# A change to a kernel

A Trainium2 kernel in raw Bass. Each change is traced through the code before it is run; then its result is given, and at the end why.

## The inputs

The reference program's inputs, by name, type and shape:

~~~text
x: float32 [8, 128, 512]
itok_B_0_7: int32 [8]
itok_B_2_6: int32 [8]
itok_B_0_23: int32 [8]
itok_Bx16_0_63: int32 [8, 16]
itok_B_207_1644: int32 [8]
L0_cond_W: float32 [512, 512]
L0_cond_Wr: float32 [8, 512]
L0_cond_A: float32 [8, 16, 512]
L0_cond_B: float32 [8, 512, 16]
L1_cond_W_gate: float32 [1376, 512]
L1_cond_W_up: float32 [1376, 512]
L1_cond_W_down: float32 [512, 1376]
L1_cond_A_gate: float32 [1, 16, 16, 512]
L1_cond_B_gate: float32 [1, 16, 1376, 16]
L1_cond_A_up: float32 [1, 16, 16, 512]
L1_cond_B_up: float32 [1, 16, 1376, 16]
L1_cond_A_down: float32 [1, 16, 16, 1376]
L1_cond_B_down: float32 [1, 16, 512, 16]
L2_cond_W: float32 [512, 512]
L2_cond_b: float32 [512]
L2_cond_lora_As: float32 [32, 512, 16]
L2_cond_lora_Bs: float32 [32, 16, 512]
L3_cond_Wq: float32 [4096, 512]
L3_cond_Wk: float32 [1024, 512]
L3_cond_Wv: float32 [1024, 512]
L3_cond_Wo: float32 [512, 4096]
L3_cond_q_norm_w: float32 [128]
L3_cond_k_norm_w: float32 [128]
L3_cond_k_cache: float32 [64, 32, 8, 128]
L3_cond_v_cache: float32 [64, 32, 8, 128]
~~~

## The kernel

This version passes the check below. Parts that the changes do not touch are left out, as marked.

~~~python
import concourse.bass as bass
from concourse import mybir
from contextlib import ExitStack
import numpy as np
P = 128
NB, T, D = 8, 128, 512
NT = NB * T
C = D // P
HALF = 512
E, R = 8, 16
F = 1376
FC = (F + P - 1) // P
FR = F - (FC - 1) * P
FG = F // R
HQ, HK, DH = 32, 8, 128
REP = HQ // HK
PAGES, PSIZE, NPP = 64, 32, 16
L = NPP * PSIZE
KC = L // P
KEYS = L + T
NGP = HK // 2
UNITS = 2 * NB
EPS = 1e-6
SCALE = 1.0 / float(np.sqrt(DH))
NEG = -1e30
TWO_PI = 2.0 * np.pi
ROUND = 1.5 * 2.0 ** 23
# ... lines 28 to 30 left out
K_ID, K_BM, K_IO, K_E, K_FR, K_P, K_END = 0, 128, 136, 648, 656, 720, 721
def constants():
    k = np.zeros((P, K_END), np.float32)
    k[:, K_ID:K_BM] = np.eye(P)
    k[:, K_BM:K_IO] = np.arange(P)[:, None] // R == np.arange(NB)[None]
    k[:, K_IO:K_E] = np.arange(L)[None]
    k[:, K_E:K_FR] = np.arange(E)[None]
    k[:, K_FR:K_P] = (np.float32(1.0) / np.power(np.float32(10000.0), np.arange(0, DH, 2, dtype=np.float32) / np.float32(DH)))[None]
    k[:, K_P] = np.arange(P)
    return k
fp32, i32, u32 = mybir.dt.float32, mybir.dt.int32, mybir.dt.uint32
ALU = mybir.AluOpType
ACT = mybir.ActivationFunctionType
AX = mybir.AxisListType
def build(nc, a, out):
    with ExitStack() as ctx:
        def sb(name, shape, dt=fp32):
            return ctx.enter_context(nc.sbuf_tensor(name, shape, dt))
        const = sb("const", [P, K_END])
        xT = sb("xT", [P, C, NT])
        ints = sb("ints", [P, 2, NB], i32)
        q_w = sb("q_w", [P, DH])
        k_w = sb("k_w", [P, DH])
        banks = ctx.enter_context(nc.psum_tensor("banks", [P, 8, 512], fp32))
        layers012(nc, a, const, xT, ints, q_w, k_w, banks)
        attention(nc, a, out, const, xT, ints, q_w, k_w, banks)
def layers012(nc, a, const, xT_b, ints, q_w, k_w, banks):
    ident = const[:, K_ID:K_BM]
    blockmask = const[:, K_BM:K_IO]
    def bank(n):
        return banks[:, n, :]
    with ExitStack() as part1:
        ctx = part1
        def sb(name, shape, dt=fp32, stack=ctx):
            return stack.enter_context(nc.sbuf_tensor(name, shape, dt))
        def sem(name):
            return ctx.enter_context(nc.semaphore(name))
        xT_a = sb("xT_a", [P, C, NT], stack=part1)
        RAW = 8
# ... lines 70 to 121 left out
        def rows(src, n, m=P):
            return src[n * P:n * P + m, :]
        def blockwise(dst, n, m=P):
            return dst[:, :, n * P:n * P + m]
# ... lines 126 to 145 left out
        def fr(n):
            return P if n < FC - 1 else FR
# ... lines 148 to 200 left out
        AD_TAIL = [g for g, (k, n) in enumerate(groups) if k == "ad" and 4 * n + 4 > FC - 1][0]
        GATHERED = 16 * (6 * NB + 2 * NB)
        block = ctx.enter_context(nc.Block())
        @block.sync
        def _(sp):
            sp.dma_start(const[:, :], a["shape_constants"]).then_inc(consts_in, 16)
            for k, g in sorted(ring_groups.items()):
                if k >= RAW:
                    prev = ring_groups[k - RAW]
                    sp.wait_ge(tr_filled[prev % 2], prev // 2 + 1)
                dst, src = load_of(g)
                sp.dma_start(dst, src).then_inc(raw_in[k % RAW], 16)
        @block.gpsimd
        def _(pool):
# ... lines 215 to 220 left out
            for b in range(NB):
                k = pool.value_load(idx[0:1, b:b + 1], min_val=0, max_val=15)
                rb = slice(R * b, R * b + R)
                def row(name):
                    return a[name][0][bass.ds(k, 1)].rearrange("o r d -> (o r) d")
                pool.dma_start(ag_raw[rb, :], row("L1_cond_A_gate")).then_inc(gath_in, 16)
                pool.dma_start(au_raw[rb, :], row("L1_cond_A_up")).then_inc(gath_in, 16)
# ... lines 228 to 236 left out
            for b in range(NB):
                k = pool.value_load(idx2[0:1, b:b + 1], min_val=0, max_val=31)
                pool.dma_start(a2T[:, :, R * b:R * b + R], a["L2_cond_lora_As"][bass.ds(k, 1)].rearrange("o (c p) r -> p (o c) r", p=P)).then_inc(gath_in, 16)
                pool.dma_start(b2R[R * b:R * b + R, :], a["L2_cond_lora_Bs"][bass.ds(k, 1)].rearrange("o r d -> (o r) d")).then_inc(gath_in, 16)
            pool.wait_ge(gath_in, GATHERED)
            pool.tensor_copy(bd_sorted, bd_raw.rearrange("p b s r -> p s b r"))
# ... lines 243 to 264 left out
            def all_copied(g):
                pe.wait_ge(tr_evac[0], (g + 1) // 2)
                pe.wait_ge(tr_evac[1], g // 2)
            def linear(wT, blocks, lhs_rank, x_of, rank_of, half):
                for n in range(C):
                    k = done["lin"]
                    if k >= 2:
                        pe.wait_ge(lin_evac, k - 1)
                    dst = bank(6 + k % 2)
                    for c, m in enumerate(blocks):
                        pe.matmul(dst, wT[0:m, c, n * P:(n + 1) * P], x_of(c, m, half), start=(c == 0), stop=False)
                    pe.matmul(dst, lhs_rank[:, n * P:(n + 1) * P], rank_of(half), start=False, stop=True).then_inc(lin_filled, 1)
                    done["lin"] += 1
            def rank_products(pairs, x, half):
                for n, w in enumerate(pairs):
                    for c in range(C):
                        last = pe.matmul(bank(2 + n), w[:, c, :], x[:, c, half * HALF:(half + 1) * HALF], start=(c == 0), stop=(c == C - 1))
                last.then_inc(rank_filled, 1)
# ... lines 283 to 337 left out
        def copy_out(eng, g):
            _, dst, src = transposes_of(g)
            eng.wait_ge(tr_filled[g % 2], g // 2 + 1)
            f = nc.scalar.copy if g % 2 == 0 else nc.vector.tensor_copy
            if g == AD_TAIL:
                f(dst, src)
                n = FC - 1
                dst, src = adT[0:FR, n, :], banks[0:FR, g % 2, (n % 4) * P:(n % 4 + 1) * P]
            f(dst, src).then_inc(tr_evac[g % 2], 1)
# ... lines 347 to 366 left out
            def link(ins):
                steps[0] += 1
                ins.then_inc(dve_step, 1)
                dve.wait_ge(dve_step, steps[0])
# ... lines 371 to 375 left out
            def per_tile(col):
                return col.to_broadcast([P, NB, E])
            link(nc.vector.tensor_tensor(rt[:, 1, :, :], e_index, per_tile(rt[:, 5, :, 0:1]), ALU.is_equal))
            dve.wait_ge(router_in, 1)
            link(nc.vector.scalar_tensor_tensor(logit[:, :, :], rt[:, 1, :, :], 5.0,
                                                bank(4)[:, 0:NB * E].rearrange("p (t e) -> p t e", t=NB), ALU.mult, ALU.add))
            for t in range(NB):
                last = nc.vector.max(top[:, t, :], logit[:, t, :])
            link(last)
            for t in range(NB):
                last = nc.vector.max_index(topi[:, t, :], top[:, t, :], logit[:, t, :])
            link(last)
            link(nc.vector.tensor_copy(rt[:, 5, :, 0:2], topi[:, :, 0:2]))
            nc.vector.tensor_tensor(rt[:, 0, :, 0], top[:, :, 1], top[:, :, 0], ALU.subtract).then_inc(router_d, 1)
            dve.wait_ge(router_exp, 1)
            link(nc.vector.tensor_scalar(rt[:, 0, :, 2], rt[:, 0, :, 1], 1.0, None, ALU.add))
            link(nc.vector.reciprocal(rt[:, 0, :, 3], rt[:, 0, :, 2]))
            link(nc.vector.tensor_tensor(rt[:, 0, :, 4], rt[:, 0, :, 1], rt[:, 0, :, 3], ALU.mult))
            for k in range(2):
                link(nc.vector.tensor_tensor(rt[:, 1 + k, :, :], e_index, per_tile(rt[:, 5, :, k:k + 1]), ALU.is_equal))
                link(nc.vector.tensor_tensor(rt[:, 3 + k, :, :], rt[:, 1 + k, :, :], per_tile(rt[:, 0, :, 3 + k:4 + k]), ALU.mult))
            link(nc.vector.tensor_tensor(rt[:, 1, :, :], rt[:, 3, :, :], rt[:, 4, :, :], ALU.add))
            nc.vector.tensor_copy(gate16.rearrange("p t e r -> p (t e) r"),
                                  rt[:, 1, :, :].rearrange("p t (e o) -> p (t e) o", o=1).to_broadcast([P, NB * E, R])).then_inc(gates_ready, 1)
            dve.wait_ge(rank_filled, 1)
            dve.wait_ge(gateT_evac, 1)
            nc.vector.tensor_tensor(rank_act[:, 0, 0:HALF], bank(2), xT_b[:, 0, 0:HALF], ALU.mult)
            nc.vector.tensor_tensor(rank_act[:, 0, HALF:], bank(3), xT_b[:, 0, HALF:], ALU.mult).then_inc(rank_evac, 1)
            for g in range(END0 + 1 - END0 % 2, END1, 2):
                copy_out(dve, g)
            def block_of(x, k):
                return x[:, k % C, (k // C % 2) * HALF:(k // C % 2 + 1) * HALF]
            def residual(k, dst, src):
                dve.wait_ge(lin_filled, k + 1)
                nc.vector.tensor_tensor(block_of(dst, k), bank(6 + k % 2), block_of(src, k), ALU.add).then_inc(lin_evac, 1)
            def own_rows(srcs, half, scale, n_rank):
                dve.wait_ge(rank_filled, n_rank)
                for k, src in enumerate(srcs):
                    for b in range(HALF // T):
                        t = half * HALF + b * T
                        last = nc.vector.tensor_scalar(rank_act[:, k, t:t + T], src[:, b * T:(b + 1) * T],
                                                       blockmask[:, t // T:t // T + 1], scale, ALU.mult, ALU.mult)
                last.then_inc(rank_evac, 1)
            for k in range(2 * C):
                residual(k, xT_b, xT_a)
            n_rank = 1
            n = 0
            for half in range(2):
                n_rank += 1
                own_rows([bank(2), bank(3)], half, 0.5, n_rank)
                for fc in range(FC):
                    m = fr(fc)
                    dve.wait_ge(silu_done, n + 1)
                    nc.vector.tensor_tensor(act_T[0:m, fc, :], silu[0:m, n % 2, :], bank(3 + 2 * (n % 2))[0:m, :], ALU.mult).then_inc(gu_evac, 1)
                    n += 1
                n_rank += 1
                own_rows([bank(2)], half, 0.5, n_rank)
                for k in range((2 + half) * C, (3 + half) * C):
                    residual(k, xT_a, xT_b)
            for half in range(2):
                n_rank += 1
                own_rows([bank(2)], half, 2.0, n_rank)
                for k in range((4 + half) * C, (5 + half) * C):
                    dve.wait_ge(lin_filled, k + 1)
                    nc.vector.scalar_tensor_tensor(block_of(xT_b, k), bank(6 + k % 2), bias2[:, k % C:k % C + 1], block_of(xT_a, k),
                                                   ALU.add, ALU.add).then_inc(lin_evac, 1)
def attention(nc, a, out, const, xT, ints, q_w, k_w, banks):
    ident = const[:, K_ID:K_BM]
    key_index = const[:, K_IO:K_E]
    def bank(n):
        return banks[:, n, :]
    QKV, OUT, SNEW = bank(0), bank(2), bank(5)
    flat01 = banks[:, 0:2, :].rearrange("p n c -> p (n c)")
    QK5 = flat01[:, 0:5 * DH].rearrange("p (h d) -> p h d", h=5)
    KV = bank(1)[:, 0:2 * DH]
    VN = bank(1)[:, DH:2 * DH]
    KTN = bank(1)[:, 2 * DH:3 * DH]
    with ExitStack() as ctx:
        def sb(name, shape, dt=fp32):
            return ctx.enter_context(nc.sbuf_tensor(name, shape, dt))
        acc = sb("acc", [P, NB, D])
        lens = sb("lens", [P, NB])
        pages = sb("pages", [1, NB * NPP], i32)
        tabs = sb("tabs", [P, NB, 4, DH])
        ang = sb("ang", [P, 4, NB * DH // 2])
        wq_raw = sb("wq_raw", [P, 8, D])
        wkv_raw = sb("wkv_raw", [P, 4, D])
        wo_raw = sb("wo_raw", [P, C, 2 * REP * DH])
        wqT = sb("wqT", [P, C, 2 * REP * DH])
        wkvT = sb("wkvT", [P, C, 2, 2 * DH])
        woT = sb("woT", [P, 2 * REP, D])
        xb = sb("xb", [P, C, T])
        tab = sb("tab", [P, 4, DH])
        len_b = sb("len_b", [P, 1])
        k_raw = sb("k_raw", [P, KC, 2, DH])
        v_raw = sb("v_raw", [P, KC, 2, DH])
        mask = sb("mask", [P, L])
        sq = sb("sq", [P, 5, DH])
        ss = sb("ss", [P, 3, 5])
        half_power = sb("half_power", [P, 5])
        qn = sb("qn", [P, 5, DH])
        rope_a = sb("rope_a", [P, 5, DH])
        rope_b = sb("rope_b", [P, 5, DH])
        qr = sb("qr", [P, 5, DH])
        qT = [sb(f"qT{s}", [P, REP, T]) for s in range(2)]
        kT = [sb(f"kT{s}", [P, KEYS]) for s in range(2)]
        v_new = [sb(f"v_new{s}", [P, DH]) for s in range(2)]
        probs = [sb(f"probs{s}", [P, REP, KEYS]) for s in range(2)]
        stat = sb("stat", [P, 2, 4, REP])
        sums = sb("sums", [P, 2, 4, REP])
        pT = [sb(f"pT{s}", [P, REP, T]) for s in range(2)]
        inv_rows = sb("inv_rows", [P, REP, DH])
        invT = sb("invT", [P, REP, T])
        oT = sb("oT", [P, REP, T])
        per_unit = {}
        def sem(name, n=0):
            s = ctx.enter_context(nc.semaphore(name))
            if n:
                per_unit[name] = (s, n)
            return s
        pages_in, tabs_ready, ang_ready, sin_ready = sem("pages_in"), sem("tabs_ready"), sem("ang_ready"), sem("sin_ready")
        x_filled, x_evac = [sem("x_filled0"), sem("x_filled1")], [sem("x_evac0"), sem("x_evac1")]
        w_in = sem("w_in")
        wt_filled, wt_evac = [sem("wt_filled0"), sem("wt_filled1")], [sem("wt_evac0"), sem("wt_evac1")]
        row_in, k_in, v_in = sem("row_in"), sem("k_in"), sem("v_in")
        step = sem("step")
        pstep = sem("pstep")
        out_stored = sem("out_stored")
        proj_filled = sem("proj_filled", 1)
        squared = sem("squared", 1)
        ms_ready = sem("ms_ready", 1)
        inv_rms = sem("inv_rms", 1)
        qn_ready = sem("qn_ready", 1)
        roped = sem("roped", 1)
        ktc_filled, ktc_evac = sem("ktc_filled", 1), sem("ktc_evac", 1)
        qt_filled, qt_evac = sem("qt_filled", 1), sem("qt_evac", 1)
        ktn_filled, ktn_evac = sem("ktn_filled", 1), sem("ktn_evac", 1)
        snew_filled = sem("snew_filled", 1)
        s_filled = sem("s_filled", REP)
        masked = sem("masked", REP)
        nmax_ready = sem("nmax_ready", REP)
        exp_done = sem("exp_done", REP)
        pt_filled = [sem(f"pt_filled{c}", 1) for c in range(KC + 1)]
        pt_evac = [sem(f"pt_evac{c}", 1) for c in range(KC + 1)]
        pv_done = sem("pv_done", KC + 1)
        inv_ready = sem("inv_ready", 1)
        inv_filled, inv_evac = sem("inv_filled", 1), sem("inv_evac", 1)
        o_ready = sem("o_ready", 1)
        out_filled, out_evac = sem("out_filled", 1), sem("out_evac", 1)
        newmax, total, summed = sem("newmax", 1), sem("total", 2), sem("summed", 1)
        mask_ready = sem("mask_ready")
        count = {s.name: n for s, n in per_unit.values()}
        def wait(eng, s, u, n=None):
            k = count[s.name]
            eng.wait_ge(s, (u + 2) * k + (k if n is None else n))
        def before_first(eng, sems):
            for s in sems:
                eng.sem_inc(s, 2 * count[s.name])
        def row_count(u, n):
            return (u + 2) * (n // 2)
        def loops(eng, prepare, front, scores, tail, both, last_both):
            with eng.Fori(0, NGP) as g:
                prepare(g)
                u0 = g * UNITS
                front(u0, 0, 0, True)
                scores(u0, 0, 0)
                front(u0 + 1, 1, 0, False)
                with eng.Fori(0, NB - 1) as b:
                    u = u0 + 2 * b
                    both(u + 1, 1, b)
                    both(u + 2, 0, b + 1)
                last_both(u0 + UNITS - 1, 1, NB - 1)
                tail(u0 + UNITS - 1, 1, NB - 1, True)
        def weights_place(n):
            if n < 8:
                return wqT[:, :, n * P:(n + 1) * P]
            if n < 12:
                j, k = (n - 8) % 2, (n - 8) // 2
                return wkvT[:, :, j, k * DH:(k + 1) * DH]
            return woT[:, (n % 2) * REP:(n % 2 + 1) * REP, (n - 12) // 2 * P:((n - 12) // 2 + 1) * P]
        def pt_slot_free(eng, u, c):
            wait(eng, pv_done, u - 1) if c < 2 else wait(eng, pv_done, u, c - 1)
        block = ctx.enter_context(nc.Block())
        @block.sync
        def _(sp):
            sp.dma_start(pages[:, :], a["itok_Bx16_0_63"].rearrange("(o b) n -> o (b n)", o=1)).then_inc(pages_in, 16)
            sp.wait_ge(pages_in, 16)
            sp.wait_ge(tabs_ready, 2)
            wq = a["L3_cond_Wq"].rearrange("(g n p) d -> g p n d", g=NGP, p=P)
            wk = a["L3_cond_Wk"].rearrange("(g n p) d -> g p n d", g=NGP, p=P)
            wv = a["L3_cond_Wv"].rearrange("(g n p) d -> g p n d", g=NGP, p=P)
            wo = a["L3_cond_Wo"].rearrange("(o p) (g k) -> g p o k", p=P, g=NGP)
            def one(w, g):
                return w[bass.ds(g, 1)].rearrange("o p n d -> (o p) n d")
            with sp.Fori(0, NGP) as g:
                for par in range(2):
                    sp.wait_ge(wt_filled[par], g * 10 + 1)
                sp.dma_start(wq_raw[:, :, :], one(wq, g)).then_inc(w_in, 16)
                sp.dma_start(wkv_raw[:, 0:2, :], one(wk, g)).then_inc(w_in, 16)
                sp.dma_start(wkv_raw[:, 2:4, :], one(wv, g)).then_inc(w_in, 16)
                sp.dma_start(wo_raw[:, :, :], one(wo, g)).then_inc(w_in, 16)
                with sp.Fori(0, NB) as b:
                    u = g * UNITS + 2 * b
                    wait(sp, proj_filled, u - 1)
                    sp.dma_start(xb[:, :, :], xT[:, :, bass.ds(b * T, T)]).then_inc(row_in, 16)
                    wait(sp, roped, u - 1)
                    sp.dma_start(tab[:, :, :], tabs[:, bass.ds(b, 1), :, :].rearrange("p o k d -> p (o k) d")).then_inc(row_in, 16)
                    wait(sp, masked, u - 1)
                    sp.dma_start(len_b[:, :], lens[:, bass.ds(b, 1)]).then_inc(row_in, 16)
                    wait(sp, ktc_filled, u - 1)
                    for n in range(NPP):
                        page = sp.value_load(pages[0:1, bass.ds(b * NPP + n, 1)], min_val=0, max_val=PAGES - 1)
                        sp.dma_start(k_raw[PSIZE * (n % 4):PSIZE * (n % 4 + 1), n // 4, :, :],
                                     a["L3_cond_k_cache"][bass.ds(page, 1), :, bass.ds(2 * g, 2), :].rearrange("o s h d -> (o s) h d")).then_inc(k_in, 16)
                    wait(sp, pv_done, u - 1)
                    for n in range(NPP):
                        page = sp.value_load(pages[0:1, bass.ds(b * NPP + n, 1)], min_val=0, max_val=PAGES - 1)
                        sp.dma_start(v_raw[PSIZE * (n % 4):PSIZE * (n % 4 + 1), n // 4, :, :],
                                     a["L3_cond_v_cache"][bass.ds(page, 1), :, bass.ds(2 * g, 2), :].rearrange("o s h d -> (o s) h d")).then_inc(v_in, 16)
            wait(sp, out_evac, NGP * UNITS - 1)
            sp.dma_start(out.rearrange("b t d -> t b d"), acc[:, :, :]).then_inc(out_stored, 16)
            sp.wait_ge(out_stored, 16)
        @block.tensor
        def _(pe):
            before_first(pe, [proj_filled, ktc_filled, qt_filled, ktn_filled, snew_filled, s_filled, *pt_filled, pv_done, inv_filled, out_filled])
            for s in wt_filled:
                pe.sem_inc(s, 1)
            for t in range(NB):
                if t >= 2:
                    pe.wait_ge(x_evac[t % 2], t // 2)
                for c in range(C):
                    last = pe.transpose(bank(6 + t % 2)[:, c * P:(c + 1) * P], xT[:, c, t * T:(t + 1) * T], ident)
                last.then_inc(x_filled[t % 2], 1)
            pe.wait_ge(x_evac[0], NB // 2)
            pe.wait_ge(x_evac[1], NB // 2)
            def prepare(g):
                pe.wait_ge(w_in, (g + 1) * 64)
                for n in range(20):
                    dst = bank(6 + n % 2)
                    if n < 2:
                        wait(pe, (pt_evac[KC], inv_evac)[n], g * UNITS - 1)
                    else:
                        pe.wait_ge(wt_evac[n % 2], g * 10 + n // 2)
                    for c in range(C):
                        if n < 8:
                            src = wq_raw[:, n, c * P:(c + 1) * P]
                        elif n < 12:
                            src = wkv_raw[:, n - 8, c * P:(c + 1) * P]
                        else:
                            src = wo_raw[:, (n - 12) // 2, ((n % 2) * C + c) * P:((n % 2) * C + c + 1) * P]
                        last = pe.transpose(dst[:, c * P:(c + 1) * P], src, ident)
                    last.then_inc(wt_filled[n % 2], 1)
                pe.wait_ge(wt_evac[0], (g + 1) * 10)
                pe.wait_ge(wt_evac[1], (g + 1) * 10)
            def project(u, j, b, first):
                if j == 0:
                    pe.wait_ge(row_in, row_count(u, 48))
                wait(pe, ktn_evac, u - 1)
                for c in range(C):
                    pe.matmul(QKV, xb[:, c, :], wqT[:, c, j * REP * DH:(j + 1) * REP * DH], start=(c == 0), stop=(c == C - 1))
                for c in range(C):
                    last = pe.matmul(KV, xb[:, c, :], wkvT[:, c, j, :], start=(c == 0), stop=(c == C - 1))
                last.then_inc(proj_filled, 1)
            def cached_keys(u, j, b):
                if j == 0:
                    pe.wait_ge(k_in, row_count(u, 16 * NPP))
                wait(pe, pt_evac[KC], u - 2)
                for c in range(KC):
                    last = pe.transpose(bank(6)[:, c * P:(c + 1) * P], k_raw[:, c, j, :], ident)
                last.then_inc(ktc_filled, 1)
            def queries(u):
                wait(pe, roped, u)
                wait(pe, inv_evac, u - 2)
                for h in range(REP):
                    last = pe.transpose(bank(7)[:, h * T:(h + 1) * T], qr[:, h, :], ident)
                last.then_inc(qt_filled, 1)
                wait(pe, qn_ready, u)
                pe.transpose(KTN, qr[:, REP, :], ident).then_inc(ktn_filled, 1)
            def front(u, j, b, first):
                project(u, j, b, first)
                cached_keys(u, j, b)
                queries(u)
            def scores(u, s, b):
                q, k = qT[s], kT[s]
                wait(pe, qt_evac, u)
                wait(pe, ktn_evac, u)
                wait(pe, ktc_evac, u)
                wait(pe, exp_done, u - 1)
                for h in range(REP):
                    last = pe.matmul(SNEW[:, h * T:(h + 1) * T], q[:, h, :], k[:, L:KEYS], start=True, stop=True)
                last.then_inc(snew_filled, 1)
                for h in range(REP):
                    if h < 2:
                        wait(pe, masked, u - 1, h + 3)
                    else:
                        wait(pe, masked, u, h - 1)
                    pe.matmul(bank(3 + h % 2), q[:, h, :], k[:, 0:L], start=True, stop=True).then_inc(s_filled, 1)
            def values(u, j, c):
                wait(pe, pt_evac[c], u)
                if c == 0:
                    wait(pe, out_evac, u - 1)
                v = v_raw[:, c, j, :] if c < KC else v_new[j][:, :]
                pe.matmul(OUT, v, pT[c % 2][:, :, :].rearrange("p h t -> p (h t)"), start=(c == 0), stop=(c == KC)).then_inc(pv_done, 1)
            def attend(u, j, last_unit):
                wait(pe, exp_done, u)
                if j == 0:
                    pe.wait_ge(v_in, row_count(u, 16 * NPP))
                for c in range(KC + 1):
                    if c == 0:
                        wait(pe, pt_evac[KC], u - 1) if last_unit else wait(pe, ktc_evac, u + 1)
                    elif c == 1:
                        wait(pe, inv_evac, u - 1) if last_unit else wait(pe, qt_evac, u + 1)
                    else:
                        wait(pe, pt_evac[c - 2], u)
                    for h in range(REP):
                        last = pe.transpose(bank(6 + c % 2)[:, h * T:(h + 1) * T], probs[j][:, h, c * P:(c + 1) * P], ident)
                    last.then_inc(pt_filled[c], 1)
                    if c >= 1:
                        values(u, j, c - 1)
                wait(pe, inv_ready, u)
                wait(pe, pt_evac[KC - 1], u)
                for h in range(REP):
                    last = pe.transpose(bank(7)[:, h * T:(h + 1) * T], inv_rows[:, h, :], ident)
                last.then_inc(inv_filled, 1)
                values(u, j, KC)
            def project_out(u, j):
                wait(pe, o_ready, u)
                for h in range(REP):
                    last = pe.matmul(OUT, oT[:, h, :], woT[:, j * REP + h, :], start=(h == 0), stop=(h == REP - 1))
                last.then_inc(out_filled, 1)
            def tail(u, j, b, last_unit):
                attend(u, j, last_unit)
                project_out(u, j)
            def both(u, j, b):
                scores(u, j, b)
                attend(u - 1, 1 - j, False)
                project(u + 1, 1 - j, b, False)
                cached_keys(u + 1, 1 - j, b)
                project_out(u - 1, 1 - j)
                queries(u + 1)
            def last_both(u, j, b):
                scores(u, j, b)
                tail(u - 1, 1 - j, b, True)
            loops(pe, prepare, front, scores, tail, both, last_both)
        @block.scalar
        def _(act):
            before_first(act, [squared, ktc_evac, exp_done, pt_evac[0], pt_evac[2], pt_evac[4]])
            act.wait_ge(ang_ready, 1)
            nc.scalar.activation(ang[:, 0:2, :], ang[:, 0:2, :], ACT.Sin).then_inc(sin_ready, 1)
            for t in range(0, NB, 2):
                act.wait_ge(x_filled[0], t // 2 + 1)
                nc.scalar.copy(acc[:, t, :], bank(6)).then_inc(x_evac[0], 1)
            def prepare(g):
                for n in range(0, 20, 2):
                    act.wait_ge(wt_filled[0], g * 10 + n // 2 + 2)
                    nc.scalar.copy(weights_place(n), bank(6).rearrange("p (c t) -> p c t", c=C)).then_inc(wt_evac[0], 1)
            def squares(u, j):
                wait(act, proj_filled, u)
                wait(act, pv_done, u - 2)
                nc.scalar.copy(v_new[j][:, :], VN)
                wait(act, ms_ready, u - 1)
                nc.scalar.activation(sq[:, :, :], QK5, ACT.Square).then_inc(squared, 1)
            def cached_keys(u, j):
                wait(act, ktc_filled, u)
                wait(act, s_filled, u - 2)
                nc.scalar.copy(kT[j][:, 0:L], bank(6)).then_inc(ktc_evac, 1)
            def exps(u, s, h):
                wait(act, nmax_ready, u, h + 1)
                p = probs[s]
                nc.scalar.activation(p[:, h, 0:L], p[:, h, 0:L], ACT.Exp, bias=stat[:, s, 2, h:h + 1], scale=SCALE,
                                     accum_out=sums[:, s, 0, h:h + 1])
                nc.scalar.activation(p[:, h, L:KEYS], SNEW[:, h * T:(h + 1) * T], ACT.Exp, bias=stat[:, s, 2, h:h + 1], scale=SCALE,
                                     accum_out=sums[:, s, 1, h:h + 1]).then_inc(exp_done, 1)
            def probs_out(u, c):
                wait(act, pt_filled[c], u)
                pt_slot_free(act, u, c)
                nc.scalar.copy(pT[c % 2][:, :, :].rearrange("p h t -> p (h t)"), bank(6)).then_inc(pt_evac[c], 1)
            def front(u, j, b, first):
                squares(u, j)
                cached_keys(u, j)
            def scores(u, s, b):
                for h in range(REP):
                    exps(u, s, h)
            def tail(u, j, b, last_unit):
                for c in (0, 2, 4):
                    probs_out(u, c)
            def last_both(u, j, b):
                exps(u, j, 0)
                exps(u, j, 1)
                probs_out(u - 1, 0)
                exps(u, j, 2)
                probs_out(u - 1, 2)
                exps(u, j, 3)
                probs_out(u - 1, 4)
            def both(u, j, b):
                last_both(u, j, b)
                squares(u + 1, 1 - j)
                cached_keys(u + 1, 1 - j)
            loops(act, prepare, front, scores, tail, both, last_both)
        @block.gpsimd
        def _(pool):
            before_first(pool, [inv_rms, roped])
            pool.memset(half_power[:, :], -0.5).then_inc(pstep, 1)
            pool.wait_ge(pstep, 1)
            def front(u, j, b, first):
                if j == 0:
                    pool.wait_ge(row_in, row_count(u, 48))
                wait(pool, ms_ready, u)
                wait(pool, qn_ready, u - 1)
                nc.gpsimd.tensor_tensor(ss[:, 2, :], ss[:, 1, :], half_power[:, :], ALU.pow).then_inc(inv_rms, 1)
                wait(pool, qn_ready, u)
                h = DH // 2
                nc.gpsimd.tensor_tensor(rope_a[:, 0:REP, :], qn[:, 0:REP, :], tab[:, 0:1, :].to_broadcast([P, REP, DH]), ALU.mult)
                nc.gpsimd.tensor_tensor(rope_a[:, REP, :], qn[:, REP, :], tab[:, 1, :], ALU.mult)
                for lo, of in ((0, h), (h, 0)):
                    nc.gpsimd.tensor_tensor(rope_b[:, 0:REP, lo:lo + h], qn[:, 0:REP, of:of + h], tab[:, 2:3, lo:lo + h].to_broadcast([P, REP, h]), ALU.mult)
                    last = nc.gpsimd.tensor_tensor(rope_b[:, REP, lo:lo + h], qn[:, REP, of:of + h], tab[:, 3, lo:lo + h], ALU.mult)
                last.then_inc(pstep, 1)
                pool.wait_ge(pstep, u + 2)
                wait(pool, ktn_filled, u - 1)
                nc.gpsimd.tensor_tensor(qr[:, :, :], rope_a[:, :, :], rope_b[:, :, :], ALU.add).then_inc(roped, 1)
            def nothing(*_):
                pass
            def both(u, j, b):
                front(u + 1, 1 - j, b, False)
            loops(pool, nothing, front, nothing, nothing, both, nothing)
        @block.vector
        def _(dve):
            before_first(dve, [ms_ready, qn_ready, qt_evac, ktn_evac, masked, nmax_ready, pt_evac[1], pt_evac[3], inv_ready, inv_evac, o_ready, out_evac, newmax, total, summed])
            n = [0]
            def link(ins):
                n[0] += 1
                ins.then_inc(step, 1)
                dve.wait_ge(step, n[0])
            link(nc.vector.tensor_copy(lens[:, :], ints[:, 1, :]))
            pos = ang[:, 3, 0:NB]
            link(nc.vector.tensor_scalar(pos, lens[:, :], const[:, K_P:K_P + 1], None, ALU.add))
            f = ang[:, 2, :].rearrange("p (b i) -> p b i", b=NB)
            link(nc.vector.tensor_tensor(f, pos.rearrange("p (b o) -> p b o", o=1).to_broadcast([P, NB, DH // 2]),
                                         const[:, K_FR:K_P].rearrange("p (o i) -> p o i", o=1).to_broadcast([P, NB, DH // 2]), ALU.mult))
            for k, shift in ((0, 0.0), (1, 0.25)):
                turns, r = ang[:, 3, :], ang[:, k, :]
                link(nc.vector.tensor_scalar(turns, ang[:, 2, :], 1.0 / TWO_PI, shift, ALU.mult, ALU.add))
                link(nc.vector.tensor_scalar(turns, turns, ROUND, None, ALU.add))
                link(nc.vector.tensor_scalar(turns, turns, -ROUND, None, ALU.add))
                link(nc.vector.scalar_tensor_tensor(r, turns, -C1, ang[:, 2, :], ALU.mult, ALU.add))
                link(nc.vector.scalar_tensor_tensor(r, turns, -C2, r, ALU.mult, ALU.add))
                link(nc.vector.scalar_tensor_tensor(r, turns, -C3, r, ALU.mult, ALU.add))
                link(nc.vector.tensor_scalar(r, r, TWO_PI * shift, None, ALU.add))
                last = nc.vector.tensor_scalar(r, r, 3.1415925, -3.1415925, ALU.min, ALU.max)
                if k == 0:
                    link(last)
            last.then_inc(ang_ready, 1)
            dve.wait_ge(sin_ready, 1)
            h = DH // 2
            def rows_of(x, lo):
                return x[:, lo:lo + h].rearrange("p (o i) -> p o i", o=1).to_broadcast([P, NB, h])
            sin, cos = (ang[:, k, :].rearrange("p (b i) -> p b i", b=NB) for k in range(2))
            for k, w in enumerate((q_w, k_w)):
                nc.vector.tensor_tensor(tabs[:, :, k, 0:h], cos, rows_of(w, 0), ALU.mult)
                nc.vector.tensor_tensor(tabs[:, :, k, h:DH], cos, rows_of(w, h), ALU.mult)
                nc.vector.scalar_tensor_tensor(tabs[:, :, 2 + k, 0:h], sin, -1.0, rows_of(w, h), ALU.mult, ALU.mult)
                nc.vector.tensor_tensor(tabs[:, :, 2 + k, h:DH], sin, rows_of(w, 0), ALU.mult).then_inc(tabs_ready, 1)
            for t in range(1, NB, 2):
                dve.wait_ge(x_filled[1], t // 2 + 1)
                nc.vector.tensor_copy(acc[:, t, :], bank(7)).then_inc(x_evac[1], 1)
            def prepare(g):
                for m in range(1, 20, 2):
                    dve.wait_ge(wt_filled[1], g * 10 + m // 2 + 2)
                    nc.vector.tensor_copy(weights_place(m), bank(7).rearrange("p (c t) -> p c t", c=C)).then_inc(wt_evac[1], 1)
            def row_mask(u):
                dve.wait_ge(row_in, row_count(u, 48))
                nc.vector.tensor_scalar(mask[:, :], key_index, len_b[:, 0:1], NEG, ALU.is_ge, ALU.mult).then_inc(mask_ready, 1)
                dve.wait_ge(mask_ready, (u + 2) // 2)
            def maxima(u, s):
                if s == 0:
                    row_mask(u)
                wait(dve, snew_filled, u)
                wait(dve, exp_done, u - 1)
                nc.vector.tensor_reduce(stat[:, s, 0, :], SNEW.rearrange("p (h k) -> p h k", h=REP), AX.X, ALU.max).then_inc(newmax, 1)
                wait(dve, newmax, u)
                wait(dve, pt_filled[KC], u - 2)
                for h in range(REP):
                    wait(dve, s_filled, u, h + 1)
                    nc.vector.tensor_tensor_reduce(out=probs[s][:, h, 0:L], in0=bank(3 + h % 2), in1=mask[:, :], scale=1.0,
                                                   scalar=stat[:, s, 0, h:h + 1], op0=ALU.add, op1=ALU.max,
                                                   accum_out=stat[:, s, 1, h:h + 1]).then_inc(masked, 1)
                    wait(dve, masked, u, h + 1)
                    nc.vector.tensor_scalar(stat[:, s, 2, h:h + 1], stat[:, s, 1, h:h + 1], -SCALE, None, ALU.mult).then_inc(nmax_ready, 1)
            def inverse_sums(u, s):
                wait(dve, exp_done, u)
                nc.vector.tensor_tensor(sums[:, s, 2, :], sums[:, s, 0, :], sums[:, s, 1, :], ALU.add).then_inc(total, 1)
                wait(dve, total, u, 1)
                nc.vector.reciprocal(sums[:, s, 3, :], sums[:, s, 2, :]).then_inc(total, 1)
                wait(dve, total, u, 2)
                wait(dve, inv_filled, u - 1)
                nc.vector.tensor_copy(inv_rows[:, :, :], sums[:, s, 3, :].rearrange("p (h o) -> p h o", o=1).to_broadcast([P, REP, DH])).then_inc(inv_ready, 1)
            def probs_out(u, c):
                wait(dve, pt_filled[c], u)
                pt_slot_free(dve, u, c)
                nc.vector.tensor_copy(pT[c % 2][:, :, :].rearrange("p h t -> p (h t)"), bank(7)).then_inc(pt_evac[c], 1)
            def normalise(u):
                wait(dve, inv_filled, u)
                nc.vector.tensor_copy(invT[:, :, :].rearrange("p h t -> p (h t)"), bank(7)).then_inc(inv_evac, 1)
                wait(dve, inv_evac, u)
                wait(dve, pv_done, u)
                wait(dve, out_filled, u - 1)
                nc.vector.tensor_tensor(oT[:, :, :].rearrange("p h t -> p (h t)"), OUT, invT[:, :, :].rearrange("p h t -> p (h t)"), ALU.mult).then_inc(o_ready, 1)
            def norms(u):
                wait(dve, squared, u)
                nc.vector.tensor_reduce(ss[:, 0, :], sq[:, :, :], AX.X, ALU.add).then_inc(summed, 1)
                wait(dve, summed, u)
                wait(dve, inv_rms, u - 1)
                nc.vector.tensor_scalar(ss[:, 1, :], ss[:, 0, :], 1.0 / DH, EPS, ALU.mult, ALU.add).then_inc(ms_ready, 1)
                wait(dve, inv_rms, u)
                wait(dve, roped, u - 1)
                nc.vector.tensor_tensor(qn[:, :, :], QK5, ss[:, 2, :].rearrange("p (h o) -> p h o", o=1).to_broadcast([P, 5, DH]), ALU.mult).then_inc(qn_ready, 1)
            def add_out(u, b):
                wait(dve, out_filled, u)
                wait(dve, out_evac, u - 1)
                o = acc[:, bass.ds(b, 1), :].rearrange("p o d -> p (o d)")
                nc.vector.tensor_tensor(o, OUT, o, ALU.add).then_inc(out_evac, 1)
            def queries_out(u, s):
                wait(dve, qt_filled, u)
                wait(dve, s_filled, u - 2)
                nc.vector.tensor_copy(qT[s][:, :, :].rearrange("p h t -> p (h t)"), bank(7)).then_inc(qt_evac, 1)
                wait(dve, ktn_filled, u)
                nc.vector.tensor_copy(kT[s][:, L:KEYS], KTN).then_inc(ktn_evac, 1)
            def front(u, j, b, first):
                norms(u)
                queries_out(u, j)
            def scores(u, s, b):
                maxima(u, s)
            def attend(u, s):
                inverse_sums(u, s)
                probs_out(u, 1)
                probs_out(u, 3)
                normalise(u)
            def tail(u, j, b, last_unit):
                attend(u, j)
                add_out(u, b)
            def both(u, j, b):
                maxima(u, j)
                attend(u - 1, 1 - j)
                norms(u + 1)
                add_out(u - 1, b if j == 1 else b - 1)
                queries_out(u + 1, 1 - j)
            def last_both(u, j, b):
                maxima(u, j)
                tail(u - 1, 1 - j, b, True)
            loops(dve, prepare, front, scores, tail, both, last_both)
_INS = ['x', 'itok_B_0_7', 'itok_B_2_6', 'itok_B_0_23', 'itok_Bx16_0_63', 'itok_B_207_1644', 'L0_cond_W', 'L0_cond_Wr', 'L0_cond_A',
        'L0_cond_B', 'L1_cond_W_gate', 'L1_cond_W_up', 'L1_cond_W_down', 'L1_cond_A_gate', 'L1_cond_B_gate', 'L1_cond_A_up',
        'L1_cond_B_up', 'L1_cond_A_down', 'L1_cond_B_down', 'L2_cond_W', 'L2_cond_b', 'L2_cond_lora_As', 'L2_cond_lora_Bs',
        'L3_cond_Wq', 'L3_cond_Wk', 'L3_cond_Wv', 'L3_cond_Wo', 'L3_cond_q_norm_w', 'L3_cond_k_norm_w', 'L3_cond_k_cache',
        'L3_cond_v_cache']
def kernel(**inputs):
    import numpy as _np
    import concourse.bacc as _bacc
    from concourse import mybir as _mybir
    from concourse.bass_utils import run_bass_kernel_spmd as _run
    nc = _bacc.Bacc("TRN2", target_bir_lowering=False, num_devices=1)
    arrays, args = {}, {}
    given = {name: _np.ascontiguousarray(inputs[name]) for name in _INS}
    given["shape_constants"] = constants()
    for name, x in given.items():
        arrays[f"in_{name}"] = x
        args[name] = nc.dram_tensor(f"in_{name}", x.shape, _mybir.dt.from_np(x.dtype), kind="ExternalInput").ap()
    out = nc.dram_tensor("out_0", (NB, T, D), _mybir.dt.float32, kind="ExternalOutput").ap()
    build(nc, args, out)
    r = _run(nc, [arrays], core_ids=[0])
    return r.results[0]["out_0"]
~~~

## The check

Each version is built for the chip and then run in the instruction-level simulator with its race detector on. The run must end, and the outputs must be finite and agree with the reference within bounds. A version can fail by a data race, a semaphore race, a deadlock, NaN or inf, wrong values, a read of memory that it has not written, or a refusal by the build. The simulator fills memory that was never written with NaN and refuses most reads of bytes that still belong to an earlier tile.

## Change 1, to the kernel above

~~~diff
--- before.py
+++ after.py
@@ -470,6 +470,7 @@
         k_raw = sb("k_raw", [P, KC, 2, DH])
         v_raw = sb("v_raw", [P, KC, 2, DH])
         mask = sb("mask", [P, L])
+        unused = sb("unused", [P, 1])
         sq = sb("sq", [P, 5, DH])
         ss = sb("ss", [P, 3, 5])
         half_power = sb("half_power", [P, 5])
@@ -579,15 +580,17 @@
                     wait(sp, proj_filled, u - 1)
                     sp.dma_start(xb[:, :, :], xT[:, :, bass.ds(b * T, T)]).then_inc(row_in, 16)
                     wait(sp, roped, u - 1)
-                    sp.dma_start(tab[:, :, :], tabs[:, bass.ds(b, 1), :, :].rearrange("p o k d -> p (o k) d")).then_inc(row_in, 16)
+                    table = tabs[:, bass.ds(b, 1), :, :].rearrange("p o k d -> p (o k) d")
+                    sp.dma_start(tab[:, 0:2, :], table[:, 0:2, :]).then_inc(row_in, 16)
                     wait(sp, masked, u - 1)
+                    wait(sp, ktc_filled, u - 1)
                     sp.dma_start(len_b[:, :], lens[:, bass.ds(b, 1)]).then_inc(row_in, 16)
-                    wait(sp, ktc_filled, u - 1)
                     for n in range(NPP):
                         page = sp.value_load(pages[0:1, bass.ds(b * NPP + n, 1)], min_val=0, max_val=PAGES - 1)
                         sp.dma_start(k_raw[PSIZE * (n % 4):PSIZE * (n % 4 + 1), n // 4, :, :],
                                      a["L3_cond_k_cache"][bass.ds(page, 1), :, bass.ds(2 * g, 2), :].rearrange("o s h d -> (o s) h d")).then_inc(k_in, 16)
                     wait(sp, pv_done, u - 1)
+                    sp.dma_start(tab[:, 2:4, :], table[:, 2:4, :]).then_inc(row_in, 16)
                     for n in range(NPP):
                         page = sp.value_load(pages[0:1, bass.ds(b * NPP + n, 1)], min_val=0, max_val=PAGES - 1)
                         sp.dma_start(v_raw[PSIZE * (n % 4):PSIZE * (n % 4 + 1), n // 4, :, :],
@@ -629,7 +632,7 @@
                 pe.wait_ge(wt_evac[1], (g + 1) * 10)
             def project(u, j, b, first):
                 if j == 0:
-                    pe.wait_ge(row_in, row_count(u, 48))
+                    pe.wait_ge(row_in, row_count(u, 64))
                 wait(pe, ktn_evac, u - 1)
                 for c in range(C):
                     pe.matmul(QKV, xb[:, c, :], wqT[:, c, j * REP * DH:(j + 1) * REP * DH], start=(c == 0), stop=(c == C - 1))
@@ -779,7 +782,7 @@
             pool.wait_ge(pstep, 1)
             def front(u, j, b, first):
                 if j == 0:
-                    pool.wait_ge(row_in, row_count(u, 48))
+                    pool.wait_ge(row_in, row_count(u, 64))
                 wait(pool, ms_ready, u)
                 wait(pool, qn_ready, u - 1)
                 nc.gpsimd.tensor_tensor(ss[:, 2, :], ss[:, 1, :], half_power[:, :], ALU.pow).then_inc(inv_rms, 1)
@@ -844,7 +847,7 @@
                     dve.wait_ge(wt_filled[1], g * 10 + m // 2 + 2)
                     nc.vector.tensor_copy(weights_place(m), bank(7).rearrange("p (c t) -> p c t", c=C)).then_inc(wt_evac[1], 1)
             def row_mask(u):
-                dve.wait_ge(row_in, row_count(u, 48))
+                dve.wait_ge(row_in, row_count(u, 64))
                 nc.vector.tensor_scalar(mask[:, :], key_index, len_b[:, 0:1], NEG, ALU.is_ge, ALU.mult).then_inc(mask_ready, 1)
                 dve.wait_ge(mask_ready, (u + 2) // 2)
             def maxima(u, s):
@@ -857,6 +860,7 @@
                 wait(dve, pt_filled[KC], u - 2)
                 for h in range(REP):
                     wait(dve, s_filled, u, h + 1)
+                    nc.vector.memset(unused[:, :], 0.0)
                     nc.vector.tensor_tensor_reduce(out=probs[s][:, h, 0:L], in0=bank(3 + h % 2), in1=mask[:, :], scale=1.0,
                                                    scalar=stat[:, s, 0, h:h + 1], op0=ALU.add, op1=ALU.max,
                                                    accum_out=stat[:, s, 1, h:h + 1]).then_inc(masked, 1)
~~~

### Trace

1. Hunks in order.
 - `unused`: new SBUF tile [P, 1], 4 bytes per partition of data.
 - SP row loop: the `tab` load becomes two loads, `tab[:, 0:2, :]` at the old place and `tab[:, 2:4, :]` after `wait(sp, pv_done, u - 1)`. Each adds 16 to `row_in`. `wait(sp, ktc_filled, u - 1)` moves above the `len_b` load.
 - PE `project`, Pool `front`, DVE `row_mask`: the `row_in` count goes from 48 to 64 per row.
 - DVE `maxima`: a memset of `unused` before each `tensor_tensor_reduce`.

2. `unused`: nothing reads it and only DVE writes it. The growth is tiny. The memset is an fp32 SBUF write, legal on the Vector engine. Can two memsets collide on the same bytes? Between them stands `wait(dve, masked, u, h + 1)`, met by the reduce issued after the first memset. The Trainium skill's page on PSUM calls the VectorE queue strict FIFO, and its VectorE page says the next operation does not start until the pipe empties. The neighbouring reduce reads none of these bytes, and the `s_filled` wait still precedes it. No fault found here.

3. Shapes: `table` is [P, 4, DH]. Slices 0:2 and 2:4 match `tab` and together cover all four planes. Pool reads planes 0 and 1 for `rope_a`, and 2 and 3 for `rope_b`, after its `row_in` wait. Each row now makes four increments, 64 in all: xb, tab low, len_b, tab high. `row_count(0, 64)` = 2 * 32 = 64 and `row_count(2, 64)` = 4 * 32 = 128, so the arithmetic agrees with the number of loads.

4. Is the overwrite of `tab` safe? Both parts follow `wait(sp, roped, u - 1)`, and `roped` of unit u-1 follows Pool's last `rope_a` and `rope_b` through `pstep`. That line closes it. `len_b` still follows the `masked` wait, whose last user `row_mask` precedes it on DVE. Moving `ktc_filled` earlier can at most delay `len_b`: unit u-1's `cached_keys` on PE needs the previous row's loads only, so that wait can be met.

5. First row, g = 0, b = 0, u = 0. `pv_done` has KC + 1 = 5 per unit and starts at 2 * 5 = 10 by `before_first`. `wait(sp, pv_done, -1)` asks (−1 + 2) * 5 + 5 = 10, already met. `row_in` reaches 64, and PE `project(0)`, Pool and `row_mask` pass. `project(1)` has j = 1 and does not wait on `row_in`.

6. Second row, b = 1, u = 2. SP waits for `proj_filled`, `roped`, `masked` and `ktc_filled` of unit 1, issuing three loads: `row_in` can reach 64 + 48 = 112. The fourth load, tab high, stands behind `wait(sp, pv_done, 1)`, which asks (1 + 2) * 5 + 5 = 20. Does anything deliver 20 before PE needs 128?

7. PE order in the inner loop's first trip is `both(1, 1, 0)`: `scores(1)`, `attend(0)`, `project(2)`, and later `queries(2)`. `attend(0)` performs `values(0, 0, c)` for c = 0 to 4, taking `pv_done` from 10 to 15. `project(2)` then has j = 0 and executes `pe.wait_ge(row_in, row_count(2, 64))`, that is 128.

8. Unit 1's five `pv_done` increments come from `attend(1)`, called in `both(2, 0, 1)` after `scores(2)`, hence after `project(2)` in the PE stream. No other engine increments `pv_done`. So PE waits at `row_in` 112 for 128, SP waits at `pv_done` 15 for 20, and each holds what the other needs. The previous placement had only the `v_raw` loads behind that wait; these are awaited through `v_in` inside `attend(2)`, later than `attend(1)`, so no cycle existed.

9. Could the other engines break the cycle? Pool in `front(2)` waits on the same 128. DVE in `norms(2)` needs `squared`, which needs `proj_filled` of unit 2. ACT `squares(2)` needs that too. None increments `row_in` or `pv_done`. A middle row, such as u = 8, has the same relation, and the last is never reached.

10. Weighing: the tab, count and memset questions yield no fault. The cycle between SP's `wait(sp, pv_done, u - 1)` and PE's raised `row_in` wait does not depend on timing and strikes at the second batch row of the first group, before any output is stored. The forecast is a deadlock.

Verdict before the run: it deadlocks (chance of passing: 2 in 100).

### Result

The version deadlocked.

~~~text
DeadlockException: Deadlock detected!
simulate(): machine quiescent with 6 timeline(s) still parked — deadlock:
  Core 0: PE waits for SP, SP waits for PE.
  The program has branches, so an instruction said to be still to come may never run.
  Core 0: PE is stuck at I-2942 (EventSemaphore, just before kernel.py:638): row_in (Sem144) is 112 and must be >= 128. SP I-1917 (DMACopy, kernel.py:581) adds 16 on each pass of its loop, and SP is stuck in that loop at I-4276; 3 more instructions would add to it.
  Core 0: SP is stuck at I-4276 (FusedRegOps, just before kernel.py:593): pv_done (Sem177) is 15 and must be >= 20. PE I-2909 (Matmult, kernel.py:681) adds 1 on each pass of its loop, and PE is stuck in that loop at I-2942; 19 more instructions would add to it.
  Core 0: ACT is stuck at I-3400 (RegisterAlu, just before kernel.py:738): proj_filled (Sem150) is 4 and must be >= 5. PE I-2777 (Matmult, kernel.py:640) adds 1 on each pass of its loop, and PE is stuck in that loop at I-2942; 3 more instructions would add to it.
  Core 0: PL is stuck at I-3596 (RegisterAlu, just before kernel.py:788): row_in (Sem144) is 112 and must be >= 128. SP I-1917 (DMACopy, kernel.py:581) adds 16 on each pass of its loop, and SP is stuck in that loop at I-4276; 3 more instructions would add to it.
  Core 0: DVE is stuck at I-3927 (TensorReduce, kernel.py:890): squared (Sem151) is 4 and must be >= 5. ACT I-3290 (Activation, kernel.py:740) adds 1 on each pass of its loop, and ACT is stuck in that loop at I-3400; 3 more instructions would add to it.
~~~

## Trying a fix

Steps 6 to 8 found it: PE is at `row_in` 112 against 128, and SP is at `pv_done` 15 against 20. The upper `tab` load supplies the missing 16. It needs `roped`, not `pv_done`, so it must be issued before `wait(sp, pv_done, u - 1)`.

~~~diff
--- before.py
+++ after.py
@@ -590,6 +590,6 @@
                         sp.dma_start(k_raw[PSIZE * (n % 4):PSIZE * (n % 4 + 1), n // 4, :, :],
                                      a["L3_cond_k_cache"][bass.ds(page, 1), :, bass.ds(2 * g, 2), :].rearrange("o s h d -> (o s) h d")).then_inc(k_in, 16)
+                    sp.dma_start(tab[:, 2:4, :], table[:, 2:4, :]).then_inc(row_in, 16)
                     wait(sp, pv_done, u - 1)
-                    sp.dma_start(tab[:, 2:4, :], table[:, 2:4, :]).then_inc(row_in, 16)
                     for n in range(NPP):
                         page = sp.value_load(pages[0:1, bass.ds(b * NPP + n, 1)], min_val=0, max_val=PAGES - 1)
~~~

All four `row_in` loads now precede the `pv_done` wait, so `project(2)` can reach 128, and only `v_raw` waits for `attend(1)`. The load still follows `roped` of the previous unit, so it overwrites nothing in use. The next row's first `row_in` increment follows `proj_filled`, which follows PE's count of all 64. The memsets of `unused` are the small remaining risk, because the first run stopped early. Chance of passing: 94 in 100.

The patched version passed the check.

The pass confirms that the circular wait is gone, and the check found no second fault; the patched version was not run on a chip. The patch cures the fault with no added wait. It keeps the split of `tab`, the count of 64, the moved `ktc_filled` wait and the memset, and gives up only the upper load's place behind `pv_done`. No run tested those hunks alone. No other printed place needs the same repair.

## Why change 1 failed

A load that `project`'s `row_in` wait counts may stand only behind waits that can be met, by whichever engine, before PE passes that `row_in` wait. The rule comes from the code and the message: neither instruction stream can pass its own wait. Before the change, all three counted loads preceded the `pv_done` wait. On a chip the same two waits cannot be met either, so the kernel would hang there (not run).

The trace in hindsight. The forecast was right. Steps 6 to 8 decided it, and the result prints their four numbers. Step 9's claim that the other engines cannot break the cycle is borne out by ACT parked on `proj_filled`, DVE on `squared` and Pool on `row_in`. The patched version passed with the `unused` memset of step 2, the count of step 3 and the move of `ktc_filled` of step 4 all in place.

To carry over. When a load is moved behind another wait but still counts toward a shared semaphore, check that the increments meeting that wait, from whichever engine, do not depend on the consumer first passing its own wait. Where the consumer makes them itself, they must come before its wait in its own instruction stream.
